# A change to a kernel

A Trainium2 kernel in raw Bass. Each change is traced through the code before it is run; then its result is given, and at the end why.

## The inputs

From the reference program:

~~~python
kernel_name = 'mk_decoder_preln_d1_seqx_r8_3a9c43'
~~~

The reference program's inputs, by name, type and shape:

~~~text
x: float32 [16, 128, 256]
ctx_2048: float32 [16, 128, 256]
L0_attn_Wq: float32 [256, 256]
L0_attn_Wk: float32 [256, 64]
L0_attn_Wv: float32 [256, 64]
L0_attn_Wo: float32 [256, 256]
L0_attn_head_scales: float32 [8]
L0_xattn_time_decay: float32 [256]
L0_xattn_time_first: float32 [256]
L0_ffn_w_gate: float32 [1024, 256]
L0_ffn_w_up: float32 [1024, 256]
L0_ffn_w_down: float32 [256, 1024]
~~~

## The kernel

This version passes the check below. Parts that the changes do not touch are left out, as marked.

~~~python
from contextlib import ExitStack
import numpy as np
import concourse.bass as bass
from concourse import mybir
F32 = mybir.dt.float32
F32R = mybir.dt.float32r
BF16 = mybir.dt.bfloat16
ALU = mybir.AluOpType
ACT = mybir.ActivationFunctionType
AX = mybir.AxisListType
P = 128
NB = 16
C = 256
KC = C // P
H, KVH, DH = 8, 2, 32
REP = H // KVH
NQK = H + KVH
QKW = NQK * DH
# ... lines 19 to 22 left out
LN_EPS = 1e-5
# ... lines 24 to 27 left out
NP = NB // 2
TOK = 2 * P
T1 = P + 1
# ... lines 31 to 33 left out
def need(eng, sem, count):
    if count <= 0:
        return
    eng.wait_ge(sem, count)
# ... lines 38 to 41 left out
    return ap.broadcast_to(shape)
def upto(count, n):
# ... lines 44 to 62 stand in the diff
        def sb(name, shape, dt=F32):
            return ctx.enter_context(nc.sbuf_tensor(name, shape, dt))
        def two(name, shape, dt=F32):
            return [sb(f"{name}{p}", shape, dt) for p in range(2)]
        def sem(name):
            return ctx.enter_context(nc.semaphore(name))
        bank = [ctx.enter_context(nc.psum_tensor(f"bank{i}", [P, 512], F32)) for i in range(2)]
        wide = ctx.enter_context(nc.psum_tensor("wide", [P, 3, 1024], F32))
        x_res = sb("x_res", [P, NB, C])
# ... lines 72 to 104 left out
        decay = sb("decay", [P, KC * T1])
# ... lines 106 to 127 left out
        with ExitStack() as ph:
            def sa(name, shape, dt=F32):
                return [ph.enter_context(nc.sbuf_tensor(f"{name}{p}", shape, dt)) for p in range(2)]
# ... lines 131 to 136 left out
            xn = sa("a_xn", [P, C])
            xT = sa("a_xT", [P, C])
            rot_c = sa("a_rot_c", [P, QKW])
            rot_s = sa("a_rot_s", [P, QKW])
            qk = sa("a_qk", [P, QKW])
# ... lines 142 to 144 left out
            g_diag = sa("a_g_diag", [104, H * P], F32R)
            e_s = sa("a_e_s", [P, H * P])
            e_g = sa("a_e_g", [P, H * P])
            hs_in = ph.enter_context(nc.sbuf_tensor("hs_in", [P, REP], F32))
            head_mix = ph.enter_context(nc.sbuf_tensor("head_mix", [P, REP], F32))
            st6 = ph.enter_context(nc.sbuf_tensor("a_st6", [P, NB, 6], F32))
# ... lines 151 to 156 stand in the diff
            dir_hl = sa("a_dir_hl", [P, 192], F32R)
            mx = sa("a_mx", [P, H])
# ... lines 159 to 170 left out
            carry = sa("b_carry", [P, 1])
            bst6 = sa("b_st6", [P, 6])
            bmv = sa("b_mv", [P, 2])
            bve = sa("b_ve", [P, 1])
            brstd = sa("b_rstd", [P, 1])
            bxn = sa("b_xn", [P, C])
            e_in = sa("b_e_in", [P, KC * T1])
            ev_in = sa("b_ev_in", [P, KC * T1])
            e_now = sa("b_e_now", [P, KC * P])
            ev_now = sa("b_ev_now", [P, KC * P])
            sum_e = sa("b_sum_e", [P, KC * T1])
            sum_ev = sa("b_sum_ev", [P, KC * T1])
            num = sa("b_num", [P, KC * P])
            dnm = sa("b_dnm", [P, KC * P])
            lnb = sa("b_ln", [P, KC * P])
            invb = sa("b_inv", [P, KC * P])
            y = sa("b_y", [P, KC * P])
            seg = lambda a, n: a[:, :].rearrange("c (s t) -> c s t", s=KC, t=n)
            lnd = sa("a_lnd", [P, REP * P])
            inv = sa("a_inv", [P, REP * P])
            att = sa("a_att", [P, REP * P])
            scores = wide[:, 0, :]
            scoresT = wide[:, 1, :]
            geo = wide[:, 2, :]
            rows = scores[:, 0:5 * P]
            turn, pj = bank[0], bank[1]
            pv_num, pv_den = bank[0], bank[1]
# ... lines 198 to 204 stand in the diff
            B = {n: sem(f"sb_{n}") for n in names}
        c_xn = two("c_xn", [P, 2, C])
# ... lines 207 to 216 left out
        yo = two("c_yo", [P, C])
# ... lines 218 to 221 left out
        mneg = two("c_mneg", [P, 2])
        shift = two("c_shift", [P, 2])
# ... lines 224 to 234 left out
        h_both = [[sb(f"c_h_{n}{p}", [P, FB, TOK], F32R) for n in ("hi", "lo")] for p in range(2)]
# ... lines 236 to 247 left out
        D = {n: sem(f"sc_{n}") for n in names}
        s_y = [sem(f"s_y{i}") for i in range(2)]
        with ExitStack() as ph:
# ... lines 251 to 257 left out
            def _(sp):
# ... lines 259 to 291 left out
                for u in range(NP):
                    for i in range(2):
                        sp.wait_ge(D["yo"], 2 * u + i + 1)
                        sp.dma_start(out[2 * u + i, :, :], yo[i][:, :]).then_inc(s_y[i], 16)
                for i in range(2):
                    sp.wait_ge(s_y[i], 16 * NP)
            @block.gpsimd
            def _(pool):
                pool.wait_ge(s_init, 19)
                def deviation(g):
# ... lines 302 to 307 stand in the diff
                    need(pool, D["xn"], 2 * (u - 1))
                    need(pool, D["ve"], u + 1)
                    need(pool, D["mneg"], u + 1)
                    nc.gpsimd.tensor_tensor(c_rstd[p][:, :], c_ve[p][:, :], neg_half[:, 0:2], ALU.pow).then_inc(D["rstd"], 1)
                    need(pool, D["rstd"], u + 1)
                    nc.gpsimd.tensor_tensor(shift[p][:, :], mneg[p][:, :], c_rstd[p][:, :], ALU.mult).then_inc(D["shift"], 1)
                def scales(u, p):
                    need(pool, D["rs"], u + 1)
                    need(pool, D["ts"], u - 1)
                    nc.gpsimd.tensor_tensor(dg[p][:, :].rearrange("t (i s) -> t i s", i=2), spread(ident[:, :], 1, 2),
                                            spread(rs[p][:, :], 2, P), ALU.mult).then_inc(D["dg"], 1)
                def body(f, m, b, c, d):
# ... lines 320 to 325 left out
                        nc.gpsimd.tensor_tensor(qk[p][:, :], rot_c[p][:, :], rot_s[p][:, :], ALU.add).then_inc(A["qk"], 1)
# ... lines 327 to 340 left out
                        nc.gpsimd.tensor_tensor(seg(ev_now[p], P), seg(e_now[p], P), v, ALU.mult).then_inc(B["evn"], 1)
                    if f is not None:
                        u, p = f
                        need(pool, A["hl"], 4 * u + 2)
                        for c, step in ((8, 64), (40, 56)):
                            nc.gpsimd.tensor_tensor(parts(dir_hl[p], c, step), proj_v[p][:, :, 0, :],
                                                    parts(dir_hl[p], 0, 64).bitcast(F32), ALU.subtract).then_inc(A["hl"], 1)
                    if b is not None:
                        u, p = b
                        need(pool, B["xn"], u - 1)
                        need(pool, B["ve"], u + 1)
                        nc.gpsimd.tensor_tensor(brstd[p][:, :], bve[p][:, :], neg_half[:, 0:1], ALU.pow).then_inc(B["rstd"], 1)
                def low(u, p, j):
                    if j == 0:
                        need(pool, D["had"], 2 * (u - 1))
                    need(pool, D["hi"], 4 * u + j + 1)
# ... lines 357 to 363 stand in the diff
                    if m is not None:
                        low(*m, 1)
                    if f is not None:
                        scales(*f)
                    if m is not None:
                        low(*m, 2)
                    if m is not None:
                        low(*m, 3)
                def attention(r):
                    if r == NB + 1:
                        scales(0, 0)
# ... lines 375 to 380 stand in the diff
                nc.scalar.preload_act_table_set("natural_log_exp_and_others")
                act.wait_ge(s_init, 19)
                def ternary(n):
                    act.wait_ge(s_wq, 3)
                    raw = w_raw_all[:, bass.ts(n, PIECE)]
                    nc.scalar.activation(raw, raw, ACT.Identity, scale=w_inv[:, bass.ds(n, 1)],
                                         bias=round_c[:, :]).then_inc(s_rnd, 1)
                    act.wait_ge(s_rnd, n + 1)
                    nc.scalar.activation(w_tern_all[:, bass.ts(n, PIECE)], raw, ACT.Sign,
                                         bias=unround_c[:, :]).then_inc(s_tern, 1)
# ... lines 391 to 400 left out
                def scale2(u, p, i):
                    need(act, D["qs2"], 2 * u + i + 1)
                    need(act, D["t2"], 2 * (u - 1) + i + 1)
                    nc.scalar.activation(qm2[i][:, :], wide[:, 1 + i, :], ACT.Identity,
                                         scale=qs2[p][:, i:i + 1], bias=round_c[:, :]).then_inc(D["qm2"], 1)
# ... lines 406 to 409 left out
                def normed(u, p):
                    need(act, D["shift"], u + 1)
                    need(act, D["t"], u - 1)
                    if u < 2:
                        act.wait_ge(s_tern, PIECES - 2 + u)
                    for i in range(2):
                        nc.scalar.activation(c_xn[p][:, i, :], x_res[:, 2 * u + i, :], ACT.Identity,
                                             scale=c_rstd[p][:, i:i + 1], bias=shift[p][:, i:i + 1]).then_inc(D["xn"], 1)
                def turned(u, p):
                    need(act, D["t"], u + 1)
                    need(act, D["hx"], u - 1)
                    nc.scalar.copy(x3T[p][:, :], c_turn[:, :]).then_inc(D["x3T"], 1)
                def rounded(u, p):
                    need(act, D["qs"], u + 1)
                    need(act, D["qb"], u - 1)
                    for i in range(2):
                        nc.scalar.activation(qm[p][:, i * C:(i + 1) * C], hx[u][:, i * C:(i + 1) * C], ACT.Identity,
                                             scale=qs[p][:, i:i + 1], bias=round_c[:, :]).then_inc(D["qm"], 1)
# ... lines 428 to 436 left out
                def decays(u, p):
# ... lines 438 to 444 left out
                    for k in range(KC):
                        nc.scalar.activation(seg(e_in[p], T1)[:, k, 1:T1], kt[:, k * P:k * P + P], ACT.Exp,
                                             bias=guard_n[:, k:k + 1]).then_inc(B["e"], 1)
                    for k in range(KC):
                        nc.scalar.activation(seg(e_now[p], P)[:, k, 1:P], kt[:, k * P + 1:k * P + P], ACT.Exp,
                                             bias=first_g[:, k:k + 1]).then_inc(B["en"], 1)
                def geometric_weights(u, p):
# ... lines 452 to 458 stand in the diff
                        need(act, A["proj"], u - 1)
                        nc.scalar.copy(xT[p][:, :], turn[:, 0:C]).then_inc(A["xT"], 1)
# ... lines 461 to 464 left out
                    if m is not None:
# ... lines 466 to 469 left out
                        nc.scalar.copy(row_sb[p][:, :], rows[0:40, 0:3 * P]).then_inc(A["grow"], 1)
                        nc.scalar.copy(stack[p][0:64, :, :], rows[0:64, 3 * P:5 * P].rearrange("r (a t) -> r a t", a=2)).then_inc(A["stk"], 1)
                        need(act, A["grow"], u + 1)
                        need(act, A["nm"], u - 1)
                        nc.scalar.copy(m_row[p][0:8, :], row_sb[p][0:8, 0:P]).then_inc(A["mrow"], 1)
# ... lines 475 to 477 left out
                    if f is not None:
                        u, p = f
                        need(act, A["rot"], 3 * (u + 1))
                        if u == 4:
# ... lines 482 to 495 stand in the diff
                        need(act, A["tq"], u - 1)
                        nc.scalar.copy(split_q[p][:, :].rearrange("t (h s d) -> t h s d", h=H, s=2)[:, :, 0, :],
                                       qk[p][:, 0:H * DH].rearrange("t (h d) -> t h d", h=H)).then_inc(A["hi"], 1)
                        nc.scalar.copy(split_k[p][:, 0:512 // 2].rearrange("t (g r d) -> t g r d", g=KVH, r=4),
                                       spread(qk[p][:, H * DH:QKW].rearrange("t (g d) -> t g d", g=KVH), 2, 4)).then_inc(A["hi"], 1)
                    if b is not None:
                        u, p = b
                        need(act, A["pd"], u + 1)
                        need(act, A["inv"], u - 1)
                        nc.scalar.activation(lnd[p][:, :], pv_den[:, :], ACT.Ln).then_inc(A["ln"], 1)
# ... lines 506 to 511 stand in the diff
                        decays(*c)
                    if m is not None:
# ... lines 514 to 516 left out
                        nc.scalar.activation(e_s[p][:, :], scoresT[:, :], ACT.Exp, scale=SCALE).then_inc(A["es"], 1)
                    if m is not None and m[0] == NB - 1:
                        geometric_weights(*m)
                    if f is not None:
# ... lines 521 to 526 left out
                        for c, step in ((0, 64), (32, 72)):
                            nc.scalar.copy(parts(dir_hl[p], c, step), proj_v[p][:, :, 0, :]).then_inc(A["hl"], 1)
                        if u == 2:
                            act.wait_ge(s_dld, 2 * 16)
                            nc.scalar.activation(decay_w[:, :], decay_in[:, :], ACT.Exp).then_inc(s_dcy, 1)
                            act.wait_ge(s_dcy, 1)
                            nc.scalar.activation(decay_e[:, :], decay_w[:, :], ACT.Exp, scale=-1.0).then_inc(s_dcy, 1)
                        if 1 <= u <= 3:
                            n = u - 1
                            act.wait_ge(s_ffld[n], 16)
                            if n:
# ... lines 538 to 553 stand in the diff
                    if m is not None:
                        high(*m, 1)
                    if m is not None:
                        silu(*m, 2)
                    if b is not None:
                        turned2(*b, 1)
                    if f is not None:
                        rounded(*f)
                    if h is not None:
                        scale2(*h, 0)
                    if m is not None:
                        high(*m, 2)
                    if m is not None:
                        silu(*m, 3)
                    if f is not None:
                        channels(*f)
                    if h is not None:
                        turned2(*h, 0)
# ... lines 572 to 589 stand in the diff
                pe.wait_ge(s_idn, 16)
                def gate_up(u, p, j):
                    if j == 0:
                        need(pe, D["qT"], u + 1)
# ... lines 594 to 629 left out
                def turn_x(u, p):
                    need(pe, D["xn"], 2 * (u + 1))
                    need(pe, D["srow"], u)
                    need(pe, A["att"], NB - 2 if u == 0 else NB)
                    for k in range(KC):
                        for i in range(2):
                            at = (2 * k + i) * P
                            mm = nc.tensor.transpose(c_turn[:, at:at + P], c_xn[p][:, i, k * P:k * P + P], ident[:, :])
                    mm.then_inc(D["t"], 1)
                def transformed(u, p):
                    need(pe, D["x3T"], u + 1)
                    if u == 0:
                        pe.wait_ge(s_cst, 4)
                        need(pe, A["grow"], NB)
                    else:
                        need(pe, D["qm"], 2 * u)
                        need(pe, D["yo"], 2 * (u - 3))
                        need(pe, A["x1"], NB)
                        need(pe, B["x2"], NB - 2 + max(0, min(u - 2, 2)))
                    for i in range(2):
                        for k in range(KC):
                            mm = nc.tensor.matmul(hx[u][:, i * C:(i + 1) * C], x3T[p][:, (2 * k + i) * P:(2 * k + i + 1) * P],
                                                  had256[:, k, :], start=(k == 0), stop=(k == KC - 1))
                    mm.then_inc(D["hx"], 1)
                def turned_back(u, p):
                    need(pe, D["qb"], u + 1)
                    need(pe, D["yo"], 2 * (u - 3) + 1)
                    for k in range(KC):
                        for i in range(2):
                            at = (2 * k + i) * P
                            nc.tensor.transpose(turn_q[u][:, at:at + P], qb[p][:, i * C + k * P:i * C + k * P + P], ident_b[:, :])
                    need(pe, D["dg"], u + 1)
                    nc.tensor.matmul(turn_s[u], ones[:, :], dg[p][:, :], start=True, stop=True).then_inc(D["ts"], 1)
                def idle_work(dst, n):
                    for _ in range(n):
                        nc.tensor.matmul(dst[:, 0:P], ones[:, :], ones[:, :], start=True, stop=True)
                def context_out(u, p):
                    need(pe, B["y"], u + 1)
                    if u >= NB - 2:
                        need(pe, D["yo"], 2 * (u - NB + 1))
                        need(pe, D["qm"], 2 * (u - NB + 5))
                    need(pe, A["ln"], upto(u + 3, NB))
                    need(pe, A["x1"], upto(u + 2, NB))
                    need(pe, B["x2"], u)
                    for k in range(KC):
                        mm = nc.tensor.transpose(yt[:, k * P:k * P + P], y[p][:, k * P:k * P + P], ident[:, :])
                    mm.then_inc(B["yt"], 1)
                def keys(u, p):
                    need(pe, B["xn"], u + 1)
# ... lines 679 to 696 left out
                def body(f, m, b, c, d):
# ... lines 698 to 802 left out
                    if f is not None:
# ... lines 804 to 808 left out
                        need(pe, A["mx"], u)
                        need(pe, A["stk"], u)
                        for j, sp in enumerate([split_q[p]] * 4 + [split_k[p]] * 4):
                            mm = nc.tensor.transpose(scores[:, j * P:j * P + P].bitcast(F32R),
                                                     sp[:, (j % 4) * P:(j % 4) * P + P], ident_r[:, :])
# ... lines 814 to 819 stand in the diff
                            pe.wait_ge(s_wox, REP)
                        need(pe, A["att"], u + 1)
                        need(pe, A["ln"], u + 1)
                        for i in range(REP):
# ... lines 824 to 848 stand in the diff
                        if f is None:
                            need(pe, D["srow"], NP)
                            need(pe, D["yo"], 2 * b[0] - 1)
# ... lines 852 to 865 left out
                def attention(r):
                    body(*slots(r, NB, 5))
                    if r == NB:
                        transformed(0, 0)
                def pair(r):
                    if r in (3, 4):
                        context_out(NB - 5 + r, (r + 1) % 2)
                    feed(*slots(r, NP, 4))
                woven(attention, pair)
            @block.vector
            def _(dve):
# ... lines 877 to 888 left out
                for p in range(2):
                    nc.vector.memset(seg(e_in[p], T1)[:, :, 0:1], 0.0).then_inc(s_b0, 1)
                    nc.vector.memset(seg(ev_in[p], T1)[:, :, 0:1], 0.0).then_inc(s_b0, 1)
                    nc.vector.memset(seg(e_now[p], P)[:, :, 0:1], 1.0).then_inc(s_b0, 1)
                def statistics(g):
                    dve.wait_ge(s_xin[g], 16)
                    for u in range(4 * g, 4 * g + 4):
                        nc.vector.bn_stats(st6[:, u, :], x_res[:, u, :]).then_inc(A["st6"], 1)
                    dve.wait_ge(A["st6"], 4 * (g + 1))
                    for u in range(4 * g, 4 * g + 4):
                        nc.vector.bn_aggr(mv[:, u, :], st6[:, u, :]).then_inc(A["mv"], 1)
# ... lines 900 to 905 stand in the diff
                def gated(u, p, j):
                    two_ = lambda a: a.rearrange("c (m t) -> c m t", m=2)
                    if j == 0:
                        need(dve, D["srow"], u + 1)
                    need(dve, D["g"], 4 * u + j + 1)
                    if u == 0:
                        dve.wait_ge(s_cst, 4)
                        dve.wait_ge(s_wox, REP)
                    need(dve, D["sl"], 4 * u + j - 1)
                    nc.vector.scalar_tensor_tensor(out=two_(z[j % 2][:, :]), in0=two_(gate), scalar=w_scale[:, 0:1],
                                                   in1=spread(s_row[p][:, :], 1, 2), op0=ALU.mult, op1=ALU.mult).then_inc(D["z"], 1)
                def hidden(u, p, j):
                    n = 4 * u + j
                    need(dve, D["sl"], n + 1)
                    need(dve, D["u"], n + 1)
                    need(dve, D["bf"], 2 * (n - 1))
                    nc.vector.tensor_tensor(hh[j % 2][:, :], up, sl[j % 2][:, :], ALU.mult).then_inc(D["h"], 1)
                    need(dve, D["h"], n + 1)
                    need(dve, D["hi"], n - 1)
                    need(dve, D["lo"], n - 1)
                    lo, hi = hh[j % 2][:, 0:TOK], hh[j % 2][:, TOK:2 * TOK]
                    nc.vector.tensor_tensor(hb[j % 2][:, 0:TOK], lo, hi, ALU.add).then_inc(D["bf"], 1)
                    nc.vector.tensor_tensor(hb[j % 2][:, TOK:2 * TOK], lo, hi, ALU.subtract).then_inc(D["bf"], 1)
# ... lines 929 to 958 left out
                def pair_stats(u, p):
                    need(dve, B["x2"], 2 * u + 2)
                    need(dve, D["mv"], 2 * (u - 1))
                    for i in range(2):
                        nc.vector.bn_stats(c_st6[p][:, i, :], x_res[:, 2 * u + i, :]).then_inc(D["st6"], 1)
                    need(dve, D["rstd"], u - 1)
                    need(dve, D["xn"], 2 * (u - 1))
                    need(dve, D["st6"], 2 * (u + 1))
                    nc.vector.memset(c_ve[p][:, :], LN_EPS).then_inc(D["eps"], 1)
                    for i in range(2):
                        nc.vector.bn_aggr(c_mv[p][:, i, :], c_st6[p][:, i, :]).then_inc(D["mv"], 1)
                    need(dve, D["eps"], u + 1)
                    need(dve, D["mv"], 2 * (u + 1))
                    nc.vector.tensor_scalar(mneg[p][:, :], c_mv[p][:, :, 0], -1.0, None, ALU.mult).then_inc(D["mneg"], 1)
                    nc.vector.tensor_tensor(c_ve[p][:, :], c_mv[p][:, :, 1], c_ve[p][:, :], ALU.add).then_inc(D["ve"], 1)
                def pair_scale(u, p):
                    need(dve, D["hx"], u + 1)
                    need(dve, D["amc"], u - 1)
                    nc.vector.tensor_reduce(am[p][:, :], hx[u].rearrange("t (i c) -> t i c", i=2), AX.X, ALU.max,
                                            apply_absolute_value=True).then_inc(D["am"], 1)
                    need(dve, D["am"], u + 1)
                    need(dve, D["rs"], u - 1)
                    nc.vector.tensor_scalar(amc[p][:, :], am[p][:, :], Q_EPS, None, ALU.max).then_inc(D["amc"], 1)
                    need(dve, D["amc"], u + 1)
                    nc.vector.reciprocal(rcp[p][:, :], amc[p][:, :]).then_inc(D["rcp"], 1)
                    need(dve, D["rcp"], u + 1)
                    need(dve, D["qm"], 2 * (u - 1))
                    nc.vector.tensor_scalar(qs[p][:, :], rcp[p][:, :], 127.0, None, ALU.mult).then_inc(D["qs"], 1)
                    need(dve, D["dg"], u - 1)
                    need(dve, D["fac"], u - 1)
                    nc.vector.tensor_scalar(rs[p][:, :], amc[p][:, :], 1.0 / 127.0, None, ALU.mult).then_inc(D["rs"], 1)
                    need(dve, D["rs"], u + 1)
                    nc.vector.tensor_scalar(fac[:, bass.ts(u, 2)], rs[p][:, :], w_scale[:, 1:2], None, ALU.mult).then_inc(D["fac"], 1)
                def context_now(u, p):
                    need(dve, B["num"], u + 1)
                    need(dve, B["inv"], u + 1)
                    need(dve, B["yt"], u)
                    nc.vector.tensor_tensor(y[p][:, :], num[p][:, :], invb[p][:, :], ALU.mult).then_inc(B["y"], 1)
                def context_add(u, p):
# ... lines 998 to 1038 stand in the diff
                        need(dve, A["qk"], u - 1)
                        nc.vector.tensor_tensor(rot_c[p][:, :], pj[:, 0:QKW], cos_t[:, :], ALU.mult).then_inc(A["rot"], 1)
                        half = lambda a: a.rearrange("t (h s d) -> t h s d", h=NQK, s=2)
                        for s in range(2):
                            nc.vector.tensor_tensor(half(rot_s[p][:, :])[:, :, s, :], half(pj[:, 0:QKW])[:, :, 1 - s, :],
                                                    half(sin_t[:, :])[:, :, s, :], ALU.mult).then_inc(A["rot"], 1)
                        if u == 4:
                            nc.vector.tensor_scalar(w_scale[:, :], bank[1][:, PW:PW + 3], 1.0 / (P * NW), Q_EPS,
                                                    ALU.mult, ALU.max).then_inc(s_wq, 1)
# ... lines 1048 to 1066 left out
                        nc.vector.tensor_copy(stack[p][64:72, 0, :], gm[p][64:72, :]).then_inc(A["ghl"], 1)
# ... lines 1068 to 1082 left out
                    if m is not None:
# ... lines 1084 to 1087 left out
                        nc.vector.tensor_tensor(*diagonal(p), ALU.mult).then_inc(A["gd"], 1)
                    if b is not None:
                        u, p = b
                        need(dve, A["pn"], u + 1)
                        need(dve, A["inv"], u + 1)
                        need(dve, A["wo"], u)
# ... lines 1094 to 1099 stand in the diff
                        need(dve, A["dir"], u - 1)
                        qv = qk[p][:, :].rearrange("t (h d) -> t h d", h=NQK)
                        signed = dirs[:, :].rearrange("t (s h d) -> t s h d", s=2, h=H)
                        dv = dq[p][:, :].rearrange("t (a s h d) -> t a s h d", a=2, s=2, h=H)
                        nc.vector.tensor_tensor(dv[:, 0], spread(qv[:, 0:H, 0:3], 1, 2), signed, ALU.mult).then_inc(A["dq"], 1)
                        for g in range(KVH):
                            r = slice(g * REP, (g + 1) * REP)
                            nc.vector.tensor_tensor(dv[:, 1, :, r, :], spread(spread(qv[:, H + g, 0:3], 1, REP), 1, 2),
                                                    signed[:, :, r, :], ALU.mult).then_inc(A["dq"], 1)
# ... lines 1109 to 1111 left out
                        nc.vector.tensor_reduce(proj_v[p], dv, AX.X, ALU.add).then_inc(A["dir"], 1)
                    if e is not None and e[0] == 2:
# ... lines 1114 to 1117 left out
                        for i, h in enumerate((0, 2, 1, 3)):
                            nc.vector.tensor_scalar(w_o[:, i, :], w_o_raw[:, h, :], head_mix[:, h:h + 1], None,
                                                    ALU.mult).then_inc(s_wox, 1)
# ... lines 1121 to 1124 left out
                        every = w_rcp[:, :].unsqueeze(2).broadcast_to([P, 3, PIECES // 3])
                        nc.vector.tensor_copy(w_inv[:, :].rearrange("p (n k) -> p n k", n=3), every).then_inc(s_wq, 1)
# ... lines 1127 to 1139 stand in the diff
                        nc.vector.tensor_copy(ident_r[:, :], ident[:, :]).then_inc(s_cst, 1)
                        nc.vector.tensor_copy(ident_b[:, :], ident[:, :]).then_inc(s_cst, 1)
                        nc.vector.tensor_copy(pick_neg[:, :], pick_f[:, :]).then_inc(s_cst, 1)
# ... lines 1143 to 1155 stand in the diff
                        nc.vector.memset(decay[:, :], 0.0).then_inc(s_grd, 1)
                        dve.wait_ge(s_grd, 2)
                        nc.vector.tensor_scalar(guard_n[:, :], guard[:, :], -1.0, None, ALU.mult).then_inc(s_grd, 1)
                        nc.vector.tensor_tensor(first_g[:, :], first_in[:, :], guard[:, :], ALU.subtract).then_inc(s_grd, 1)
                        dve.wait_ge(s_dcy, 2)
                        for k in range(KC):
# ... lines 1162 to 1183 stand in the diff
                        pair_stats(*f)
                    if m is not None:
                        hidden(*m, 0)
                    if f is not None and f[0] in (3, 4):
                        context_add(NB - 5 + f[0], (f[0] + 1) % 2)
# ... lines 1189 to 1206 left out
                    if m is not None:
                        gated(*m, 3)
                        hidden(*m, 3)
                    if h is not None:
                        largest(*h, 1)
                    if b is not None:
                        residual(*b, 1)
# ... lines 1214 to 1224 stand in the diff
    f = (pos * inv[None, :]).astype(np.float32)
    cos, sin = np.cos(f).astype(np.float32), np.sin(f).astype(np.float32)
# ... lines 1227 to 1277 left out
~~~

## The check

Each version is built for the chip and then run in the instruction-level simulator with its race detector on. The run must end, and the outputs must be finite and agree with the reference within bounds. A version can fail by a data race, a semaphore race, a deadlock, NaN or inf, wrong values, a read of memory that it has not written, or a refusal by the build. The simulator fills memory that was never written with NaN and refuses most reads of bytes that still belong to an earlier tile.

## Change 1, to the kernel above

~~~diff
--- before.py
+++ after.py
@@ -44,19 +44,14 @@
     return min(count, n)
 def slots(r, n, stages):
     return [(r - s, (r - s) % 2) if 0 <= r - s < n else None for s in range(stages)]
-def woven(attention, pair, late=None):
-    for r in range(NB + 2):
+def woven(attention, pair, finish=None):
+    for r in range(NB + 3):
         attention(r)
     pair(1)
-    attention(NB + 2)
     pair(2)
-    if late:
-        late(NB - 2)
-    attention(NB + 3)
-    pair(3)
-    if late:
-        late(NB - 1)
-    for r in range(4, NP + 3):
+    if finish:
+        finish()
+    for r in range(3, NP + 3):
         pair(r)
 def decoder_layer(nc, t, out):
     with ExitStack() as ctx:
@@ -151,6 +146,8 @@
             mv = ph.enter_context(nc.sbuf_tensor("a_mv", [P, NB, 2], F32))
             ve = ph.enter_context(nc.sbuf_tensor("a_ve", [P, NB], F32))
             rstd = ph.enter_context(nc.sbuf_tensor("a_rstd", [P, NB], F32))
+            x_neg = ph.enter_context(nc.sbuf_tensor("a_neg", [P, NB], F32))
+            x_shift = ph.enter_context(nc.sbuf_tensor("a_shift", [P, NB], F32))
             dq = sa("a_dq", [P, 4 * H * 3])
             proj_d = sa("a_proj_d", [P, 128])
             proj_v = [a[:, :].rearrange("t (a s y) -> t a s y", a=2, s=2)[:, :, :, 0:H] for a in proj_d]
@@ -198,7 +195,7 @@
             wo_o = bank[1][:, 0:C]
             kt = wide[:, 2, 0:C]
             yt = bank[1][:, C:2 * C]
-            names = ("st6 mv ve rstd xn t1 xT proj rot qk v hi lo dq dir tq qT s mx rows mrow grow stk hl cmx ghl "
+            names = ("st6 mv ve mneg rstd shift xn t1 xT proj rot qk v hi lo dq dir tq qT s mx rows mrow grow stk hl cmx ghl "
                      "rab gm gd sT nm es geo eg pd pn vn ln inv att wo x1").split()
             A = {n: sem(f"sa_{n}") for n in names}
             names = "carry st6 eps mv ve rstd xn kt e en ev evn se sev num dnm ln inv y yt x2".split()
@@ -302,6 +299,10 @@
                     pool.wait_ge(A["ve"], g + 1)
                     nc.gpsimd.tensor_tensor(rstd[:, 4 * g:4 * g + 4], ve[:, 4 * g:4 * g + 4], neg_half[:, :],
                                             ALU.pow).then_inc(A["rstd"], 1)
+                    pool.wait_ge(A["mneg"], g + 1)
+                    pool.wait_ge(A["rstd"], g + 1)
+                    nc.gpsimd.tensor_tensor(x_shift[:, 4 * g:4 * g + 4], x_neg[:, 4 * g:4 * g + 4], rstd[:, 4 * g:4 * g + 4],
+                                            ALU.mult).then_inc(A["shift"], 1)
                 deviation(0)
                 pool.wait_ge(s_cld, 7 * 16)
                 def normal(u, p):
@@ -357,7 +358,7 @@
                     nc.gpsimd.tensor_tensor(h_lo[p][:, j::FQ, :], hb[j % 2][:, :].rearrange("c (m t) -> c m t", m=2),
                                             h_hi[p][:, j::FQ, :].bitcast(F32), ALU.subtract).then_inc(D["lo"], 1)
                 def feed(f, m, h, b):
-                    if f is not None:
+                    if f is not None and f[0] > 1:
                         normal(*f)
                     if m is not None:
                         low(*m, 0)
@@ -375,6 +376,8 @@
                     if r == NB - 1:
                         normal(0, 0)
                     body(*slots(r, NB, 5))
+                    if r == NB + 1:
+                        normal(1, 1)
                 woven(attention, lambda r: feed(*slots(r, NP, 4)))
             @block.scalar
             def _(act):
@@ -452,7 +455,14 @@
                     need(act, A["geo"], u + 1)
                     need(act, A["pn"], u - 1)
                     nc.scalar.activation(e_g[p][:, :], geo[:, :], ACT.Exp).then_inc(A["eg"], 1)
-                def body(f, m, b, c, d):
+                def context_inverse(u, p):
+                    need(act, B["dnm"], u + 1)
+                    need(act, B["inv"], u - 1)
+                    nc.scalar.activation(lnb[p][:, :], dnm[p][:, :], ACT.Ln).then_inc(B["ln"], 1)
+                    need(act, B["ln"], u + 1)
+                    need(act, B["y"], u - 1)
+                    nc.scalar.activation(invb[p][:, :], lnb[p][:, :], ACT.Exp, scale=-1.0).then_inc(B["inv"], 1)
+                def body(e, f, m, b, c, d):
                     if f is not None:
                         u, p = f
                         need(act, A["t1"], u + 1)
@@ -482,14 +492,8 @@
                             act.wait_ge(s_wq, 1)
                         need(act, A["vn"], u - 1)
                         nc.scalar.copy(v_in[p][:, :], pj[:, QKW:PW]).then_inc(A["v"], 1)
-                    if d is not None:
-                        u, p = d
-                        need(act, B["dnm"], u + 1)
-                        need(act, B["inv"], u - 1)
-                        nc.scalar.activation(lnb[p][:, :], dnm[p][:, :], ACT.Ln).then_inc(B["ln"], 1)
-                        need(act, B["ln"], u + 1)
-                        need(act, B["y"], u - 1)
-                        nc.scalar.activation(invb[p][:, :], lnb[p][:, :], ACT.Exp, scale=-1.0).then_inc(B["inv"], 1)
+                    if d is not None and m is not None:
+                        context_inverse(*d)
                     if f is not None:
                         u, p = f
                         need(act, A["qk"], u + 1)
@@ -506,6 +510,8 @@
                         need(act, A["ln"], u + 1)
                         need(act, A["att"], u - 1)
                         nc.scalar.activation(inv[p][:, :], lnd[p][:, :], ACT.Exp, scale=-1.0).then_inc(A["inv"], 1)
+                    if d is not None and m is None and d[0] < NB - 2:
+                        context_inverse(*d)
                     if c is not None and m is not None:
                         decays(*c)
                     if c is not None and m is None:
@@ -538,16 +544,23 @@
                                 act.wait_ge(s_wabs, n)
                             nc.scalar.activation(w_junk, w_raw[n][:, :], ACT.Abs,
                                                  accum_out=w_abs[:, n:n + 1]).then_inc(s_wabs, 1)
+                    if e is not None:
+                        u, p = e
+                        need(act, A["t1"], u - 1)
+                        if u % 4 == 0:
+                            act.wait_ge(A["shift"], u // 4 + 1)
+                        nc.scalar.activation(xn[p][:, :], x_res[:, u, :], ACT.Identity, scale=rstd[:, u:u + 1],
+                                             bias=x_shift[:, u:u + 1]).then_inc(A["xn"], 1)
                 def feed(f, m, h, b):
                     if m is not None:
                         silu(*m, 0)
-                    if f is not None:
+                    if f is not None and f[0] > 1:
                         normed(*f)
                     if m is not None:
                         silu(*m, 1)
                     if m is not None:
                         high(*m, 0)
-                    if f is not None:
+                    if f is not None and f[0] > 1:
                         turned(*f)
                     if b is not None:
                         scale2(*b, 1)
@@ -572,18 +585,24 @@
                     if m is not None:
                         high(*m, 3)
                 def attention(r):
-                    if r >= NB + 2:
-                        nc.scalar.preload_act_table_set("natural_log_exp_and_others")
                     if r == NB:
                         turned(0, 0)
-                    body(*slots(r, NB, 5))
+                    body(*slots(r + 1, NB, 6))
                     if r == NB - 1:
                         normed(0, 0)
                     if r == NB:
                         rounded(0, 0)
                     if r == NB + 1:
                         channels(0, 0)
-                woven(attention, lambda r: feed(*slots(r, NP, 4)))
+                        normed(1, 1)
+                    if r == NB + 2:
+                        turned(1, 1)
+                def finish():
+                    nc.scalar.preload_act_table_set("natural_log_exp_and_others")
+                    for u in (NB - 2, NB - 1):
+                        context_inverse(u, u % 2)
+                attention(-1)
+                woven(attention, lambda r: feed(*slots(r, NP, 4)), finish)
             @block.tensor
             def _(pe):
                 pe.wait_ge(s_init, 19)
@@ -814,6 +833,8 @@
                         mm.then_inc(A["tq"], 1)
                     if m is not None and m[0] == NB - 1:
                         geometric(*m)
+                    if b is not None and b[0] == NB - 1:
+                        turned_back(0, 0)
                     if b is not None:
                         u, p = b
                         if u == 0:
@@ -824,25 +845,27 @@
                             mm = nc.tensor.matmul(wo_o, att[p][:, i * P:i * P + P], w_o[:, i, :],
                                                   start=(i == 0), stop=(i == REP - 1))
                         mm.then_inc(A["wo"], 1)
-                    if b is not None and b[0] == NB - 1:
-                        turned_back(0, 0)
                     if d is not None and d[0] < NB - 2:
                         context_out(*d)
+                    if b is not None and b[0] == NB - 1:
+                        turn_x(1, 1)
                 def feed(f, m, h, b):
                     done = NP if f is None else f[0]
                     if m is not None:
                         gate_up(*m, 0)
+                    if f is not None and f[0] == 1:
+                        transformed(*f)
                     if h is not None:
                         hadamard(*h, 0, 0)
                     if m is not None:
                         gate_up(*m, 1)
                     if h is not None:
                         hadamard(*h, 0, 1)
-                    if f is not None:
+                    if f is not None and f[0] > 1:
                         turn_x(*f)
                     if m is not None:
                         gate_up(*m, 2)
-                    if f is not None:
+                    if f is not None and f[0] > 1:
                         transformed(*f)
                     if b is not None:
                         turn2(*b, 1)
@@ -900,6 +923,8 @@
                     dve.wait_ge(A["mv"], 4 * (g + 1))
                     nc.vector.tensor_scalar(ve[:, 4 * g:4 * g + 4], mv[:, 4 * g:4 * g + 4, 1], LN_EPS, None,
                                             ALU.add).then_inc(A["ve"], 1)
+                    nc.vector.tensor_scalar(x_neg[:, 4 * g:4 * g + 4], mv[:, 4 * g:4 * g + 4, 0], -1.0, None,
+                                            ALU.mult).then_inc(A["mneg"], 1)
                 statistics(0)
                 dve.wait_ge(A["rstd"], 1)
                 dve.wait_ge(s_init, 19)
@@ -998,41 +1023,67 @@
                     need(dve, B["yt"], u + 1)
                     need(dve, A["wo"], upto(u + 3, NB))
                     nc.vector.tensor_tensor(x_res[:, u, :], x_res[:, u, :], yt, ALU.add).then_inc(B["x2"], 1)
-                def body(e, f, m, b, c, d):
+                def scans(u, p):
+                    need(dve, B["e"], KC * (u + 1))
+                    need(dve, B["dnm"], u)
+                    nc.vector.tensor_tensor_scan(sum_e[p][:, :], decay[:, :], e_in[p][:, :], 0.0,
+                                                 ALU.mult, ALU.add).then_inc(B["se"], 1)
+                    need(dve, B["ev"], u + 1)
+                    need(dve, B["num"], u)
+                    nc.vector.tensor_tensor_scan(sum_ev[p][:, :], decay[:, :], ev_in[p][:, :], 0.0,
+                                                 ALU.mult, ALU.add).then_inc(B["sev"], 1)
+                def denominator(u, p):
+                    need(dve, B["se"], u + 1)
+                    need(dve, B["en"], KC * (u + 1))
+                    need(dve, B["ln"], u)
+                    nc.vector.tensor_tensor(seg(dnm[p], P), seg(sum_e[p], T1)[:, :, 0:P], seg(e_now[p], P),
+                                            ALU.add).then_inc(B["dnm"], 1)
+                def numerator(u, p):
+                    need(dve, B["sev"], u + 1)
+                    need(dve, B["evn"], u + 1)
+                    need(dve, B["y"], u)
+                    nc.vector.tensor_tensor(seg(num[p], P), seg(sum_ev[p], T1)[:, :, 0:P], seg(ev_now[p], P),
+                                            ALU.add).then_inc(B["num"], 1)
+                def body(e, f, m, b, c, d, g):
                     if d is not None:
-                        u, p = d
-                        need(dve, B["e"], KC * (u + 1))
-                        need(dve, B["dnm"], u)
-                        nc.vector.tensor_tensor_scan(sum_e[p][:, :], decay[:, :], e_in[p][:, :], 0.0,
-                                                     ALU.mult, ALU.add).then_inc(B["se"], 1)
-                        need(dve, B["ev"], u + 1)
-                        need(dve, B["num"], u)
-                        nc.vector.tensor_tensor_scan(sum_ev[p][:, :], decay[:, :], ev_in[p][:, :], 0.0,
-                                                     ALU.mult, ALU.add).then_inc(B["sev"], 1)
+                        scans(*d)
+                    if g is not None and g[0] < NB - 2:
+                        context_add(*g)
+                    if c is not None:
+                        u, p = c
+                        need(dve, A["wo"], u + 1)
+                        need(dve, B["yt"], u - 1)
+                        nc.vector.tensor_tensor(x_res[:, u, :], x_res[:, u, :], wo_o, ALU.add).then_inc(A["x1"], 1)
+                    if c is not None:
+                        u, p = c
+                        need(dve, A["x1"], u + 1)
+                        need(dve, B["mv"], u - 1)
+                        need(dve, B["carry"], u - 1)
+                        nc.vector.memset(carry[p][:, :], 0.0).then_inc(B["carry"], 1)
+                        nc.vector.bn_stats(bst6[p][:, :], x_res[:, u, :]).then_inc(B["st6"], 1)
+                        need(dve, B["rstd"], u - 1)
+                        need(dve, B["xn"], u - 1)
+                        need(dve, B["st6"], u + 1)
+                        nc.vector.memset(bve[p][:, :], LN_EPS).then_inc(B["eps"], 1)
+                        nc.vector.bn_aggr(bmv[p][:, :], bst6[p][:, :]).then_inc(B["mv"], 1)
+                        need(dve, B["eps"], u + 1)
+                        need(dve, B["mv"], u + 1)
+                        nc.vector.tensor_tensor(bve[p][:, :], bmv[p][:, 1:2], bve[p][:, :], ALU.add).then_inc(B["ve"], 1)
+                    if m is not None:
+                        u, p = m
+                        need(dve, A["s"], u + 1)
+                        need(dve, A["rows"], u - 1)
+                        nc.vector.tensor_reduce(mx[p][:, :], scores[:, :].rearrange("t (h s) -> t h s", h=H),
+                                                AX.X, ALU.max).then_inc(A["mx"], 1)
                     if c is not None:
                         u, p = c
                         need(dve, B["rstd"], u + 1)
                         need(dve, B["kt"], u - 1)
                         nc.vector.tensor_scalar(bxn[p][:, :], x_res[:, u, :], bmv[p][:, 0:1], brstd[p][:, :],
                                                 ALU.subtract, ALU.mult).then_inc(B["xn"], 1)
-                    if m is not None:
-                        u, p = m
-                        need(dve, A["s"], u + 1)
-                        need(dve, A["rows"], u - 1)
-                        nc.vector.tensor_reduce(mx[p][:, :], scores[:, :].rearrange("t (h s) -> t h s", h=H),
-                                                AX.X, ALU.max).then_inc(A["mx"], 1)
                     if d is not None:
-                        u, p = d
-                        need(dve, B["se"], u + 1)
-                        need(dve, B["en"], KC * (u + 1))
-                        need(dve, B["ln"], u)
-                        nc.vector.tensor_tensor(seg(dnm[p], P), seg(sum_e[p], T1)[:, :, 0:P], seg(e_now[p], P),
-                                                ALU.add).then_inc(B["dnm"], 1)
-                        need(dve, B["sev"], u + 1)
-                        need(dve, B["evn"], u + 1)
-                        need(dve, B["y"], u)
-                        nc.vector.tensor_tensor(seg(num[p], P), seg(sum_ev[p], T1)[:, :, 0:P], seg(ev_now[p], P),
-                                                ALU.add).then_inc(B["num"], 1)
+                        denominator(*d)
+                        numerator(*d)
                     if f is not None:
                         u, p = f
                         need(dve, A["proj"], u + 1)
@@ -1094,6 +1145,8 @@
                         nc.vector.tensor_tensor(att[p][:, :], pv_num[:, :], inv[p][:, :], ALU.mult).then_inc(A["att"], 1)
                     if d is not None and d[0] < NB - 2:
                         context_now(*d)
+                    if b is not None and b[0] == NB - 1:
+                        pair_stats(1, 1)
                     if f is not None:
                         u, p = f
                         need(dve, A["qk"], u + 1)
@@ -1127,13 +1180,6 @@
                     if e is not None and e[0] < 4:
                         if e[0]:
                             statistics(e[0])
-                    if e is not None:
-                        u, p = e
-                        need(dve, A["t1"], u - 1)
-                        if u % 4 == 0:
-                            dve.wait_ge(A["rstd"], u // 4 + 1)
-                        nc.vector.tensor_scalar(xn[p][:, :], x_res[:, u, :], mv[:, u, 0:1], rstd[:, bass.ds(u, 1)],
-                                                ALU.subtract, ALU.mult).then_inc(A["xn"], 1)
                     if e is not None and e[0] == 0:
                         dve.wait_ge(s_idn, 16)
                         dve.wait_ge(s_cld, 7 * 16)
@@ -1143,13 +1189,6 @@
                     if e is not None and e[0] == 9:
                         dve.wait_ge(s_ffc, 2 * 16)
                         nc.vector.tensor_copy(had512[:, :, :].rearrange("p a b -> p (a b)"), had_f[:, :]).then_inc(s_cst, 1)
-                    if d is not None and d[0] < NB - 2:
-                        context_add(*d)
-                    if b is not None:
-                        u, p = b
-                        need(dve, A["wo"], u + 1)
-                        need(dve, B["yt"], u - 1)
-                        nc.vector.tensor_tensor(x_res[:, u, :], x_res[:, u, :], wo_o, ALU.add).then_inc(A["x1"], 1)
                     if e is not None and e[0] == 3:
                         dve.wait_ge(s_dld, 2 * 16)
                         nc.vector.tensor_scalar(guard[:, :], first_in[:, :], 0.0, None, ALU.max).then_inc(s_grd, 1)
@@ -1162,22 +1201,18 @@
                             nc.vector.tensor_scalar(decay[:, k * T1 + 1:(k + 1) * T1],
                                                     ones[:, :],
                                                     decay_e[:, k:k + 1], None, ALU.mult).then_inc(s_grd, 1)
-                    if b is not None:
-                        u, p = b
-                        need(dve, A["x1"], u + 1)
-                        need(dve, B["mv"], u - 1)
-                        need(dve, B["carry"], u - 1)
-                        nc.vector.memset(carry[p][:, :], 0.0).then_inc(B["carry"], 1)
-                        nc.vector.bn_stats(bst6[p][:, :], x_res[:, u, :]).then_inc(B["st6"], 1)
-                        need(dve, B["rstd"], u - 1)
-                        need(dve, B["xn"], u - 1)
-                        need(dve, B["st6"], u + 1)
-                        nc.vector.memset(bve[p][:, :], LN_EPS).then_inc(B["eps"], 1)
-                        nc.vector.bn_aggr(bmv[p][:, :], bst6[p][:, :]).then_inc(B["mv"], 1)
-                        need(dve, B["eps"], u + 1)
-                        need(dve, B["mv"], u + 1)
-                        nc.vector.tensor_tensor(bve[p][:, :], bmv[p][:, 1:2], bve[p][:, :], ALU.add).then_inc(B["ve"], 1)
                 def feed(f, m, h, b):
+                    if f is not None and f[0] == 1:
+                        gated(*m, 0)
+                        gated(*m, 1)
+                        hidden(*m, 0)
+                        gated(*m, 2)
+                        hidden(*m, 1)
+                        pair_scale(*f)
+                        gated(*m, 3)
+                        hidden(*m, 2)
+                        hidden(*m, 3)
+                        return
                     if m is not None:
                         gated(*m, 0)
                     if f is not None:
@@ -1214,11 +1249,20 @@
                 def attention(r):
                     if r == NB - 3:
                         pair_stats(0, 0)
-                    body(*slots(r + 1, NB, 6))
+                    body(*slots(r + 1, NB, 7))
                     if r == NB:
                         pair_scale(0, 0)
+                def pair(r):
+                    if r == 2:
+                        scans(NB - 1, (NB - 1) % 2)
+                    feed(*slots(r, NP, 4))
+                def finish():
+                    denominator(NB - 1, (NB - 1) % 2)
+                    context_now(NB - 2, NB % 2)
+                    numerator(NB - 1, (NB - 1) % 2)
+                    context_now(NB - 1, (NB - 1) % 2)
                 attention(-1)
-                woven(attention, lambda r: feed(*slots(r, NP, 4)), lambda u: context_now(u, u % 2))
+                woven(attention, pair, finish)
 def constants():
     pos = np.arange(P, dtype=np.float32)[:, None]
     inv = (1.0 / np.float32(10000.0) ** (np.arange(0, DH, 2, dtype=np.float32) / np.float32(DH))).astype(np.float32)
~~~

### Trace

**Step 1. The hunks in order.**
- `woven`: attention now runs r = 0..18, then pair(1), pair(2), `finish`, pair(3..10). Before, attention 18 and 19 sat between pairs.
- New SBUF `x_neg`, `x_shift` [P,16]; new semaphores A["mneg"], A["shift"].
- Pool: `deviation` adds the shift product; `feed` calls `normal` only for pairs above 1; `normal(1,1)` follows body 17.
- Scalar: `context_inverse` becomes a function; `body` gains slot e and writes `xn` (moved from Vector); `normed(1,1)` moves to r=17, `turned(1,1)` to r=18; `finish` inverts 14 and 15.
- Tensor: `turned_back(0,0)` goes ahead of `wo`; `turn_x(1,1)` ends body 17; `transformed(1)` comes early in feed 1.
- Vector: x1 and the second statistics move from slot b to slot c; `context_add` moves from d to slot g; `mx` goes before `bxn`; scans 15 open pair 2; `finish` completes 14 and 15; feed 1 gets its own order.

**Step 2. The new normalisation.** Vector writes `x_neg` after `dve.wait_ge(A["mv"], 4 * (g + 1))`. Pool waits A["mneg"] and A["rstd"] at g+1, then writes `x_shift`. Scalar at u = 0, 4, 8, 12 waits A["shift"] ≥ u//4+1, so rstd, shift and the loaded x_res are all ordered. The value rstd·x − mean·rstd equals the old one. The buffer guard `need(act, A["t1"], u - 1)` covers xn[p], last read by transpose u−2. A scale and bias as [P,1] pointers are legal for ACTIVATE. The two buffers cost 128 bytes per partition. No reader of `xn` precedes its writer.

**Step 3. Can xn on Scalar block?** xn(r+1) closes Scalar body r, and `xT` for r+1 opens the next body. Scalar attention(-1) has only e = 0 and waits shift 1, which comes from `statistics(0)` and `deviation(0)`, both ahead of the loops. The later calls of `deviation` are left out, but Vector needed A["rstd"] at the same trips before. This closes for trip 0 on printed lines.

**Step 4. x1 one body later.** At Vector body r, g = r−5, d = r−4, c = r−3. Trip r=3: x1(0) waits wo ≥ 1, issued in Tensor body 2. Middle trip r=10: scans(6), context_add(5), x1(7). `context_out(5)` in Tensor body 9 waits y ≥ 6 (Vector body 9), x1 ≥ 7 (x1(6), body 9) and x2 ≥ 5 (x2(4), body 9). No wait points forward. Last, r=18: context_add(13), x1(15), ve(15).

**Step 5. Bank 1 between wo and yt.** Could x1(u+2) read `wo_o` while transposes write `yt` in that bank, which the Trainium skill's PSUM page calls a collision even at different columns? context_add(u) now precedes x1(u+2) on Vector and waits `need(dve, B["yt"], u + 1)`, so yt(u) has finished. The next transposes, yt(u+1), wait x1 ≥ u+3. The pair is ordered both ways.

**Step 6. Pool against the later statistics.** Pool body r ends with `need(pool, B["ve"], u + 1)` at u = r−2, now produced in Vector body r+1. For r=17 that is ve(15), in Vector body 18, behind scans(14), which need ev from Pool's c slot of body 17, ahead of the wait. `normal(1,1)` follows it and needs pair_stats(1,1) of Vector body 17. Nothing in Vector body 18 up to ve waits on shift of pair 1. Tensor's `turn_x(1,1)`, which needs that xn, stands after wo(15) and yt(13), so both are already issued. No cycle.

**Step 7. mx ahead of bxn.** Vector now waits A["s"] for m before it gives xn for c. If Tensor issued `keys(c)` ahead of the scores of m in one body, the two would wait on each other. Lines 698 to 802, which hold that order, are left out. The question stays open as a risk and is not a finding.

**Step 8. turned_back before wo.** Its waits are qb, yo and dg, so it no longer inherits wo's waits on att and ln. Does `turn_q[0]` lie in a bank that pv still uses? The declaration is left out. `transformed(0)` waits A["grow"], the reader of `rows`, which points to the score banks for hx[0]; for later pairs it waits x1 and x2, which points to bank 1. That turn_q follows hx is suggested by `need(pe, D["srow"], u)` before each transform, but not printed. For liveness, dg(0) comes from `scales(0,0)` at the start of Pool trip 17, after pair_scale(0,0) at Vector trip 16. Neither waits on wo(15).

**Step 9. turn_x(1,1) and transformed(1).** `turn_x` waits xn ≥ 4, srow ≥ 1, att ≥ 16. att(15) is in Vector body 17. The printed Vector and Pool code has no other producer for srow of pair 0, so it fits Scalar's `channels(0,0)`, ahead of `normed(1,1)`; its lines are left out. `normed(1,1)` waits s_tern at PIECES−1; before, it also came straight after body 17 apart from channels and silu(0,0), so moving it there skips no body. `transformed(1)` needs x3T 2 (Scalar trip 18), x1 16 and x2 14, both met in Vector body 18.

**Step 10. Vector feed 1.** The order is gated 0, 1, hidden 0, gated 2, hidden 1, pair_scale, gated 3, hidden 2, 3. gated(2) needs sl ≥ 1 and gated(3) sl ≥ 2; Scalar's silu(0), silu(1) come early. hidden(3) needs hi and lo ≥ 2, from parts 0 and 1. Pool's scales(1), between low 1 and low 2, needs rs from pair_scale, which stands before hidden(2). Scalar's rounded(1) needs qs from the same place. gated(1) ahead of hidden(0) asks that gate 1 not wait for h of part 0; separate D["g"] and D["u"] fit that, but the body of `gate_up` is left out.

**Step 11. The tail.** Scalar skips inverse 14 in body 18 and does 14 and 15 in `finish`. Inverse 14 needs dnm(14), Vector body 18. Vector `finish`: denominator(15) needs ln ≥ 15, Scalar's first inverse; context_now(14) needs inv 15 and yt ≥ 14; numerator(15) needs y ≥ 15, just made. context_now(15) needs yt ≥ 15, which is context_out(14) at Tensor pair(3).

**Step 12. Does that last wait close a cycle?** context_out(14) needs y ≥ 15 (already given), qm ≥ 6 (rounded(2), Scalar pair 2, before its `finish`) and x2 ≥ 14. It opens Tensor pair(3), so it needs nothing from Vector pair 3. context_out(15) at pair(4) needs x2 ≥ 15, from context_add(14) in Vector feed 3. Scans 15 in pair 2 have e, ev from trip 18. The counts are complete: every unit 0..15 gets each step once.

**Step 13. Weighing.** No certain fault is found. The riskiest new access is the later read of `wo_o` beside writes of `yt`, closed by `need(dve, B["yt"], u + 1)` in context_add placed ahead of it. What remains are the hidden Tensor order in step 7, a possible deadlock, and the hidden bank of turn_q[0] in step 8, a possible race. The forecast is a pass.

Verdict before the run: it passes the check (chance of passing: 73 in 100).

### Result

The version failed with a data race.

~~~text
PsumBankConflict: PSUM bank conflict (core 0): DVE READ(bank1) and the earlier PE WRITE(bank1) both use PSUM bank 1, partitions 0-31, and nothing orders them: the earlier instruction is PE instruction #1437 and engine DVE is only synchronized with PE instructions through #1435.
Prior Instruction I-4041 :  PE Matmult out=[dt.float32@bank1_set+384:[[512, 128], [1, 128]]] in=[dt.float32@ident_set:[[128, 128], [1, 128]], dt.float32@b_y1_set+128:[[256, 128], [1, 128]]] start_tensor_calc=True stop_tensor_calc=True is_transpose=True tile_size=(128, 128) tile_position=(0, 0)  update:S[sb_yt]++1
Current Instruction I-6598 : DVE TensorScalarPtr wait:S[sc_dn]>=2 out=[dt.float32@c_yo1_set:[[256, 128], [1, 256]]] in=[dt.float32@bank1_set:[[512, 128], [1, 256]], dt.float32@c_os0_set+1:[[2, 128], [1, 1]], dt.float32@x_res_set+256:[[4096, 128], [1, 256]]] op0=AluOpType.mult reverse0=False op1=AluOpType.add reverse1=False apply_transpose=False is_tensor_scalar_addr=False is_scalar_tensor_tensor=True is_tensor_tensor_scan=False negate_second_output=False  update:S[sc_yo]++1
~~~

## Trying a fix

The earlier write, PE #1437, updates sb_yt, reads b_y1 at +128 and writes bank1 at +384: the second transpose of `context_out(15)`, opening Tensor pair(4). The current DVE read fills c_yo1 from bank1 and x_res+256, so it is residual(0,1), in Vector feed 3. Its `sc_dn` wait covers PE only through #1435. Formerly `late(NB - 1)` produced y(15) after pair(3), so y ≥ 16 put residual(0,1) before yt(15). The new `finish()` ahead of `for r in range(3, NP + 3)` produces y(15) earlier. x2 ≥ 15 comes from context_add(14), also ahead of the residual, and qm ≥ 8 is Scalar work. The printed yo wait gives 2·(15−16+1) = 0. It must give 2 for unit 15; unit 14 keeps y after pair(2) and needs 0. Waiting in `context_out` leaves `finish` intact.

~~~diff
--- before.py
+++ after.py
@@ -686,5 +686,5 @@
                     need(pe, B["y"], u + 1)
                     if u >= NB - 2:
-                        need(pe, D["yo"], 2 * (u - NB + 1))
+                        need(pe, D["yo"], 2 * (u - NB + 2))
                         need(pe, D["qm"], 2 * (u - NB + 5))
                     need(pe, A["ln"], upto(u + 3, NB))
~~~

For unit 15 the wait becomes yo ≥ 2, reached when residual(0,1) has read bank 1; it ends Vector feed 3, so earlier Vector reads are covered too. Its `sc_dn` wait is met through PE #1435, ahead of the transposes, so no cycle appears. Unit 14 gives 0 and is skipped. The next increment likely needs pair(4) products issued after this wait. The remaining risk is a later conflict in pairs that the stopped run never reached. Chance of passing: 88 in 100.

The patched version passed the check.

The run confirms the cure: with yo ≥ 2 before `context_out(15)`, the residual's read of bank 1 is ordered before the transposes, and no later conflict or deadlock showed; the patched version was not run on a chip. The order is the one the kernel had before the change. Given up is the overlap of residual(0,1) with yt(15), which the bank forbids, and with the Tensor work queued behind `context_out(15)`; `finish` stays. That the next `yo` increment needs pair(4) products was a guess, marked likely.

## Why change 1 failed

The rule that decides is on the Trainium skill's PSUM page: two engines on one bank and quadrant at the same time collide even at disjoint columns, with status 1004 and wrong reads. Before the change, y ≥ 16 carried the order through Vector's own program order, since `context_now(15)` stood behind the residuals. On a chip the fault does harm whenever the two accesses coincide.

The trace in hindsight. Step 12 went wrong. It tested the last `context_out` calls only for deadlock: "context_out(15) at pair(4) needs x2 ≥ 15, from context_add(14) in Vector feed 3". It never evaluated the `yo` wait, and for u = 15 it did not ask what y ≥ 16 now proves. Step 5 asked about bank 1 for `wo_o` and `yt` only, and step 13 took that as the riskiest access. Step 13 was also wrong to say that only the questions of steps 7 and 8 remained, and its forecast of a pass was false.

Three printed places showed the risk: `late(NB - 1)` after `pair(3)` was removed, the `yo` count in `context_out` is 0 or below for both units it guards, and `context_add` precedes `residual(*b, 1)` in feed 3. The residual's operands are left out, but a `yo` wait guarding the `yt` write points to a shared bank.

Steps 7 and 8 left a deadlock and a race open. The patched version differs from the failing one in one count, so it keeps those lines, and its run met neither.

To carry over. When a producer is moved earlier across another stage, recompute every wait of its consumer with real numbers, and list the bank readers that were ordered only because the producer used to run after them. A printed guard whose count is 0 or below protects nothing.
